# A change to a kernel

A Trainium2 kernel in Tile for eight cores. Each change is traced through the code before it is run; then its result is given, and at the end why.

## The inputs

From the reference program:

~~~python
kernel_name = 'mk_early_fusion_d1_tok_img768_r4_66c0dc'
~~~

The reference program's inputs, by name, type and shape, before any split over the cores:

~~~text
x: bfloat16 [16, 3, 128, 128]
txt: bfloat16 [16, 32, 192]
L0_tok_conv_w: bfloat16 [192, 3, 16, 16]
L0_tok_conv_b: bfloat16 [192]
L0_tok_wq: bfloat16 [192, 192]
L0_tok_bq: bfloat16 [192]
L0_tok_wk: bfloat16 [192, 192]
L0_tok_bk: bfloat16 [192]
L0_tok_wv: bfloat16 [192, 192]
L0_tok_bv: bfloat16 [192]
L0_tok_wo: bfloat16 [192, 192]
L0_tok_bo: bfloat16 [192]
L0_attn_W_in: bfloat16 [192, 768]
L0_attn_conv_w: bfloat16 [4, 1, 384]
L0_attn_conv_b: bfloat16 [384]
L0_attn_W_x: bfloat16 [384, 80]
L0_attn_W_dt: bfloat16 [48, 384]
L0_attn_b_dt: bfloat16 [384]
L0_attn_A_log: bfloat16 [384, 16]
L0_attn_D_param: bfloat16 [384]
L0_attn_W_out: bfloat16 [384, 192]
L0_ffn_w_in: bfloat16 [1024, 192]
L0_ffn_g_in: bfloat16 [192]
L0_ffn_w_out: bfloat16 [192, 512]
L0_ffn_g_out: bfloat16 [512]
~~~

## The kernel

This version passes the check below.

~~~python
import numpy as np
import ml_dtypes
from concourse import mybir
_C8 = ("core_a", "core_b", "hbm")
BF = mybir.dt.bfloat16
F16 = mybir.dt.float16
F32 = mybir.dt.float32
AF = mybir.ActivationFunctionType
ALU = mybir.AluOpType
AX = mybir.AxisListType
LN_EPS = 1e-5
RMS_EPS = 1e-6
Q_EPS = 1e-5
ROUND_M = 12582912.0
A_LOG_MAX = 78.0
NEG_LN_EPS = 27.631021115928547
def input_shard_spec():
    return {
        "x": (_C8, None, None, None),
        "txt": (_C8, None, None),
    }
def bc(ap, axis, n):
    a = ap.unsqueeze(axis)
    sh = list(a.shape)
    sh[axis] = n
    return a.broadcast_to(sh)
def _consts():
    p = np.arange(128)
    ident = (p[:, None] == p[None, :]).astype(np.float32)
    m32 = np.zeros((128, 32), np.float32)
    m32[:96] = ((p[:96, None] % 32) == p[None, :32])
    uinc = np.zeros((128, 96), np.float32)
    uinc[:96] = (p[:96, None] <= p[None, :96])
    return np.concatenate([ident, m32, uinc], axis=1).astype(ml_dtypes.bfloat16)
def kernel(tc, ins, outs):
    nc = tc.nc
    V, S, G, T, SY = nc.vector, nc.scalar, nc.gpsimd, nc.tensor, nc.sync
    out = outs[0]
    cst_d = nc.inline_tensor(_consts(), name="cst_tab")
    from contextlib import ExitStack
    with ExitStack() as es:
        W = es.enter_context(tc.sbuf_pool(name="w", bufs=1))
        R2 = es.enter_context(tc.sbuf_pool(name="r2", bufs=2))
        P = es.enter_context(tc.psum_pool(name="ps", bufs=1))
        def bank(shape, dt=F32):
            return P.tile(shape, dt, name="pS", tag="pS", bufs=3)
        def bank2(shape, dt=F32):
            return P.tile(shape, dt, name="pC", tag="pC", bufs=2)
        def ybank(shape, dt=F32):
            return P.tile(shape, dt, name="pY", tag="pY", bufs=1)
        def wt(name, shape, dt=BF):
            return W.tile(shape, dt, name=name)
        def warm(n, rhs, alloc=ybank):
            wp = alloc([128, 512])
            for _ in range(n):
                T.matmul(wp[:], rhs[:, 0:128], rhs[:, 0:512], start=True, stop=True)
        sched = ExitStack()
        sched.enter_context(tc.manual_schedule())
        Wdt = wt("Wdt", [96, 384])
        Vbd_f = wt("warmw", [128, 512])
        V.memset(Vbd_f[:], 0.0)
        V.memset(Wdt[:], 0.0)
        xin = wt("xin", [96, 1024])
        SY.dma_start(out=xin[:], in_=ins["x"].rearrange("b c (r y) w -> (b c r) (y w)", y=8))
        cst = wt("cst", [128, 256])
        SY.dma_start(out=cst[:], in_=cst_d[:, :])
        ident = cst[:, 0:128]
        m32 = cst[0:96, 128:160]
        uinc = cst[0:96, 160:256]
        cw = wt("cw", [96, 2, 768])
        cwv = ins["L0_tok_conv_w"].rearrange("(t p) c y x -> p t (c y x)", p=96)
        for hf in range(2):
            SY.dma_start(out=cw[:, :, 384 * hf:384 * hf + 384], in_=cwv[:, :, 384 * hf:384 * hf + 384])
        wnat = wt("wnat", [96, 4, 2, 192])
        for i, k in enumerate(("wq", "wk", "wv", "wo")):
            SY.dma_start(out=wnat[:, i], in_=ins["L0_tok_" + k].rearrange("(t p) i -> p t i", p=96))
        Win = wt("Win", [128, 768])
        WinB = wt("WinB", [128, 768])
        SY.dma_start(out=Win[:], in_=ins["L0_attn_W_in"][0:128])
        cwb = wt("cwb", [128, 4, 384])
        SY.dma_start(out=cwb[:], in_=ins["L0_attn_conv_w"].rearrange("k u d -> (u k) d").partition_broadcast(128))
        SY.dma_start(out=WinB[0:64], in_=ins["L0_attn_W_in"][128:192])
        SY.dma_start(out=WinB[64:128, 0:384], in_=ins["L0_attn_W_in"][128:192, 0:384])
        Wx = wt("Wx", [128, 3, 80])
        SY.dma_start(out=Wx[:], in_=ins["L0_attn_W_x"].rearrange("(t p) o -> p t o", p=128))
        SY.dma_start(out=Wdt[0:48, :], in_=ins["L0_attn_W_dt"][:, :])
        SY.dma_start(out=Wdt[48:49, :], in_=ins["L0_attn_b_dt"].rearrange("(o d) -> o d", o=1))
        Dv = wt("Dv", [128, 3])
        SY.dma_start(out=Dv[:], in_=ins["L0_attn_D_param"].rearrange("(t p) -> p t", p=128))
        fin = wt("fin", [128, 8, 192])
        SY.dma_start(out=fin[:], in_=ins["L0_ffn_w_in"].rearrange("(p t) i -> p t i", p=128))
        fout = wt("fout", [96, 2, 512])
        SY.dma_start(out=fout[:], in_=ins["L0_ffn_w_out"].rearrange("(t p) i -> p t i", p=96))
        Wout = wt("Wout", [128, 3, 192])
        SY.dma_start(out=Wout[:], in_=ins["L0_attn_W_out"].rearrange("(t p) o -> p t o", p=128))
        gin = wt("gin", [96, 192])
        SY.dma_start(out=gin[:], in_=ins["L0_ffn_g_in"][:].partition_broadcast(96))
        gout = wt("gout", [96, 512])
        SY.dma_start(out=gout[:], in_=ins["L0_ffn_g_out"][:].partition_broadcast(96))
        wqT = wt("wqT", [97, 2, 12, 32])
        wkT = wt("wkT", [97, 2, 12, 32])
        wvT = wt("wvT", [97, 2, 192])
        woT = wt("woT", [97, 2, 192])
        V.memset(wqT[:], 0.0)
        V.memset(wkT[:], 0.0)
        cb = wt("cb", [96, 2])
        G.dma_start(out=cb[:], in_=ins["L0_tok_conv_b"].rearrange("(t p) -> p t", p=96))
        alog = wt("alog", [96, 12, 16])
        G.dma_start(out=wqT[96:97, 0, :, 0:16], in_=ins["L0_tok_bq"].rearrange("(o h d) -> o h d", o=1, d=16))
        G.dma_start(out=wkT[96:97, 0, :, 0:16], in_=ins["L0_tok_bk"].rearrange("(o h d) -> o h d", o=1, d=16))
        G.dma_start(out=wvT[96:97, 0, :], in_=ins["L0_tok_bv"].rearrange("(o i) -> o i", o=1))
        for g in range(3):
            G.dma_start(out=alog[32 * g:32 * g + 32], in_=ins["L0_attn_A_log"].rearrange("(k d) n -> d k n", d=32))
        G.dma_start(out=woT[96:97, 0, :], in_=ins["L0_tok_bo"].rearrange("(o i) -> o i", o=1))
        alT = wt("alT", [128, 3, 16])
        G.dma_start(out=alT[:], in_=ins["L0_attn_A_log"].rearrange("(t p) n -> p t n", p=128))
        H = wt("H", [96, 2, 192], F32)
        txt = wt("txt", [96, 2, 192])
        G.dma_start(out=txt[64:96], in_=ins["txt"].rearrange("b l e -> l b e"))
        W4 = wt("W4", [128, 4, 384])
        W4B = wt("W4B", [128, 2, 384])
        cbd = wt("cbd", [128, 3], F32)
        G.dma_start(out=cbd[:], in_=ins["L0_attn_conv_b"].rearrange("(t p) -> p t", p=128))
        tT = wt("tT", [97, 2, 128])
        aoT = wt("aoT", [97, 2, 128])
        V.memset(tT[96:97, 0, :], 1.0)
        V.memset(aoT[96:97, 0, :], 1.0)
        Vbd = wt("Vbd", [128, 2, 2, 3, 128])
        V.memset(Vbd[:], 0.0)
        ones = wt("ones", [128, 128], F32)
        V.memset(ones[:], 1.0)
        mhalf = wt("mhalf", [128, 2], F32)
        V.memset(mhalf[:], -0.5)
        m1536 = wt("m1536", [128, 1], F32)
        V.memset(m1536[:], 1536.0)
        mone = wt("mone", [128, 1], F32)
        V.memset(mone[:], -1.0)
        half = wt("half", [128, 1], F32)
        V.memset(half[:], 0.5)
        sgb = wt("sgb", [128, 1], F32)
        V.memset(sgb[:], -NEG_LN_EPS)
        uexc = wt("uexc", [96, 96], F32)
        G.affine_select(out=uexc[:], in_=ones[0:96, 0:96], pattern=[[-1, 96]], compare_op=ALU.is_gt, fill=0.0, base=0, channel_multiplier=1)
        xnT = wt("xnT", [128, 2, 99])
        xnTB = wt("xnTB", [128, 2, 99])
        G.memset(xnT[:, :, 0:3], 0.0)
        G.memset(xnTB[:, :, 0:3], 0.0)
        dtrT = wt("dtrT", [96, 192])
        G.memset(dtrT[:], 1.0)
        warm(6, Vbd_f)
        xp = wt("xp", [96, 8, 8, 16])
        xin4 = xin.rearrange("p (y w x) -> p w y x", y=8, w=8)
        XT = wt("XT", [128, 8, 96])
        xt_ps = [bank([128, 4, 96], BF), bank([128, 4, 96], BF)]
        for hf in range(2):
            V.tensor_copy(out=xp[:, 4 * hf:4 * hf + 4], in_=xin4[:, 4 * hf:4 * hf + 4])
        for hf in range(2):
            for w in range(4):
                T.transpose(xt_ps[hf][:, w, :], xp[:, 4 * hf + w].rearrange("p y x -> p (y x)"), ident[0:96, 0:96])
            (S.copy if hf else V.tensor_copy)(out=XT[:, 4 * hf:4 * hf + 4], in_=xt_ps[hf][:])
        WcT = wt("WcT", [128, 6, 192])
        for hf in range(2):
            cps = (bank2([128, 2, 2, 96], BF), bank([128, 1, 2, 96], BF))
            for kk in range(3):
                for t in range(2):
                    T.transpose(cps[kk // 2][:, kk % 2, t], cw[:, t, 384 * hf + 128 * kk:384 * hf + 128 * kk + 128], ident[0:96, 0:96])
            for c, n, cp in ((V.tensor_copy, 2, cps[0]), (S.copy, 1, cps[1])):
                k0 = 3 * hf + 2 * (n == 1)
                c(out=WcT[:, k0:k0 + n, :], in_=cp.rearrange("p k t e -> p k (t e)"))
        def watt(i, wT):
            wps = bank([96, 2, 192], BF)
            for ti in range(2):
                for to in range(2):
                    T.transpose(wps[:, ti, 96 * to:96 * to + 96], wnat[:, i, to, 96 * ti:96 * ti + 96], ident[0:96, 0:96])
            if i < 2:
                dst, src = wT[0:96, :, :, 0:16], wps.rearrange("p k (h d) -> p k h d", d=16)
            else:
                dst, src = wT[0:96], wps[:]
            return lambda: (S.copy if i == 3 else V.tensor_copy)(out=dst, in_=src)
        XTv = XT.rearrange("p w (b c h f) -> p c f b h w", b=2, c=3, h=8)
        t_pss = [ybank([96, 128]), bank([96, 128])]
        def conv(hf):
            for t in range(2):
                for k in range(3 * hf, 3 * hf + 3):
                    T.matmul(t_pss[t].rearrange("p (b h w) -> p b h w", b=2, h=8), WcT[:, k, 96 * t:96 * t + 96], XTv[:, k // 2, k % 2], start=k == 0, stop=k == 5)
        wt0 = watt(0, wqT)
        conv(0)
        wt0()
        wt1 = watt(1, wkT)
        conv(1)
        wt1()
        S.activation(out=tT[0:96, 0], in_=t_pss[0][:], func=AF.Identity, bias=cb[:, 0:1])
        V.tensor_scalar(out=tT[0:96, 1], in0=t_pss[1][:], scalar1=cb[:, 1:2], scalar2=None, op0=ALU.add)
        watt(2, wvT)()
        watt(3, woT)()
        qT = wt("qT", [128, 3, 128])
        kT = wt("kT", [128, 3, 128])
        for wT, dst, eng in ((wqT, qT, 0), (wkT, kT, 1)):
            qps = bank([128, 3, 128])
            wv_ = wT.rearrange("p k h d -> p k (h d)")
            for t in range(3):
                T.matmul(qps[:, t], wv_[0:97, 0, 128 * t:128 * t + 128], tT[0:97, 0], start=True, stop=False)
                T.matmul(qps[:, t], wv_[0:96, 1, 128 * t:128 * t + 128], tT[0:96, 1], start=False, stop=True)
            (V.tensor_copy if eng else S.copy)(out=dst[:], in_=qps[:])
        def w4(k):
            V.tensor_tensor(out=W4[:, k], in0=Win[:, 0:384], in1=cwb[:, k], op=ALU.mult)
        def w4b(u):
            p = slice(64 * u, 64 * u + 64)
            V.tensor_tensor(out=W4B[p], in0=bc(WinB[p, 0:384], 1, 2), in1=cwb[p, u:4:2], op=ALU.mult)
        w4(0)
        Abd = wt("Abd", [96, 12, 16, 32])
        def abd(q, eng=G):
            eng.tensor_tensor(out=Abd[:, q], in0=bc(Asp[:, 16 * q:16 * q + 16], 2, 32), in1=bc(m32, 1, 16), op=ALU.mult)
        Ae = wt("Ae", [96, 192], F32)
        Asp = wt("Asp", [96, 192])
        Ap = wt("Ap", [128, 3, 16], F32)
        G.tensor_scalar(out=Ae[:], in0=alog.rearrange("p k n -> p (k n)"), scalar1=A_LOG_MAX, scalar2=None, op0=ALU.min)
        vps = bank([128, 2, 192])
        for b in range(2):
            for u in range(2):
                o = vps[64 * u:64 * u + 64, b]
                T.matmul(o, tT[0:97, 0, 64 * b:64 * b + 64], wvT[0:97, 0], start=True, stop=False, tile_position=(0, 64 * u))
                T.matmul(o, tT[0:96, 1, 64 * b:64 * b + 64], wvT[0:96, 1], start=False, stop=True, tile_position=(0, 64 * u))
        sc = [bank2([128, 2, 512]), bank2([128, 2, 512])]
        for h4 in range(4):
            for t in range(3):
                for b in range(2):
                    T.matmul(sc[h4 // 2][64 * b:64 * b + 64, h4 % 2, 64 * t:64 * t + 64],
                             qT[32 * h4:32 * h4 + 16, t, 64 * b:64 * b + 64],
                             kT[32 * h4:32 * h4 + 16, t, 64 * b:64 * b + 64], start=True, stop=True,
                             tile_position=(32 * h4, 64 * b))
        for u in range(2):
            src = vps[64 * u:64 * u + 64].rearrange("p b (j z) -> p b j z", z=32)[:, :, :, 16 * u:16 * u + 16]
            dst = Vbd[64 * u:64 * u + 64].rearrange("p b t c z -> p b (t c) z")[:, :, :, 16 * u:16 * u + 16]
            S.copy(out=dst, in_=src)
        A = wt("A", [128, 12, 64])
        Av = A.rearrange("p (t h) m -> p h t m", h=4)
        rsf = wt("rsf", [128, 12], F32)
        rse = wt("rse", [128, 12, 16])
        rsv = rsf.rearrange("p (t h) -> p h t", h=4)
        AT = wt("AT", [128, 6, 128])
        S.activation(out=Ae[:], in_=Ae[:], func=AF.Exp)
        G.tensor_copy(out=Asp[:], in_=Ae[:])
        G.tensor_tensor(out=Asp[64:96], in0=Ae[64:96], in1=Asp[64:96], op=ALU.subtract)
        G.tensor_copy(out=H[64:96], in_=txt[64:96])
        abd(0)
        abd(1)
        G.tensor_scalar(out=Ap[:], in0=alT[:], scalar1=A_LOG_MAX, scalar2=None, op0=ALU.min)
        for q in range(2, 4):
            abd(q)
        scv = [sc[g][:, :, 0:192].rearrange("p i (t m) -> p i t m", m=64) for g in range(2)]
        mx = [R2.tile([128, 2, 3], F32, name="mx") for g in range(2)]
        for g in range(2):
            V.tensor_reduce(out=mx[g][:], in_=scv[g], axis=AX.X, op=ALU.max)
        for g in range(2):
            sub = R2.tile([128, 2, 3, 64], F32, name="sub")
            V.tensor_tensor(out=sub[:], in0=scv[g], in1=bc(mx[g][:], 3, 64), op=ALU.subtract)
            S.activation(out=Av[:, 2 * g:2 * g + 2], in_=sub[:], func=AF.Exp, scale=0.25)
        warm(7, Vbd_f)
        for g in range(2):
            tp = bank([128, 3, 128], BF)
            for t in range(3):
                T.transpose(tp[:, t], A[:, 4 * t + 2 * g:4 * t + 2 * g + 2].rearrange("p h m -> p (h m)"), ident)
            ATv = AT.rearrange("p (t g) n -> p g t n", g=2)
            S.copy(out=ATv[:, g], in_=tp[:])
            warm(1 + 2 * g, Vbd_f)
            V.tensor_reduce(out=rsv[:, 2 * g:2 * g + 2], in_=Av[:, 2 * g:2 * g + 2], axis=AX.X, op=ALU.add)
        V.reciprocal(out=rsf[:], in_=rsf[:])
        V.tensor_copy(out=rse[:], in_=bc(rsf[:], 2, 16))
        st = wt("st", [96, 2, 6], F32)
        for b in range(2):
            V.bn_stats(out=st[64:96, b], in_=H[64:96, b])
        rps = bank([96, 2, 128])
        for t in range(2):
            T.matmul(rps[:, t], rse[:, 6 * t:6 * t + 6].rearrange("p h d -> p (h d)"), ident, start=True, stop=True)
        rsT = wt("rsT", [96, 2, 128], F32)
        S.copy(out=rsT[:], in_=rps[:])
        aps = ybank([96, 2, 128])
        for t in range(2):
            for b in range(2):
                vg = Vbd[:, b, t].rearrange("p c z -> p (c z)")
                for c in range(3):
                    T.matmul(aps[:, t, 64 * b:64 * b + 64], vg[:, 96 * c:96 * c + 96], AT[:, 3 * t + c, 64 * b:64 * b + 64], start=c == 0, stop=c == 2)
        V.tensor_tensor(out=aoT[0:96], in0=aps[:], in1=rsT[:], op=ALU.mult)
        S.activation(out=Ap[:], in_=Ap[:], func=AF.Exp)
        w4(1)
        w4(2)
        warm(2, Vbd_f, bank2)
        hps = [bank([64, 192]), bank([64, 192])]
        for b in range(2):
            T.matmul(hps[b][:], aoT[0:97, 0, 64 * b:64 * b + 64], woT[0:97, 0], start=True, stop=False)
            T.matmul(hps[b][:], aoT[0:96, 1, 64 * b:64 * b + 64], woT[0:96, 1], start=False, stop=True)
        for b in range(2):
            V.bn_stats(out=st[0:64, b], in_=hps[b][:])
            S.copy(out=H[0:64, b], in_=hps[b][:])
        S.preload_act_table(AF.Silu)
        Hp = wt("Hp", [96, 2, 192], F32)
        for j in range(3):
            SY.dma_start(out=Hp[32 * j:32 * j + 32], in_=H.rearrange("(p j) b e -> j p b e", j=3)[j])
        mv = wt("mv", [96, 2, 2], F32)
        ve = wt("ve", [96, 2], F32)
        rstd = wt("rstd", [96, 2], F32)
        for b in range(2):
            V.bn_aggr(out=mv[:, b], in_=st[:, b])
        for b in range(2):
            V.tensor_scalar(out=ve[:, b:b + 1], in0=mv[:, b, 1:2], scalar1=LN_EPS, scalar2=None, op0=ALU.add)
            G.tensor_tensor(out=rstd[:, b:b + 1], in0=ve[:, b:b + 1], in1=mhalf[0:96, 0:1], op=ALU.pow)
        for q in range(4, 10):
            abd(q)
        asum = {}
        def absum(nm, src, np_):
            a_ = wt("as_" + nm, [np_, 1], F32)
            jk = R2.tile([np_, src.shape[1] * src.shape[2]], BF, name="u1", bufs=1)
            S.activation(out=jk[:], in_=src.rearrange("p a b -> p (a b)"), func=AF.Abs, accum_out=a_[:])
            asum[nm] = a_
        absum("in", fin, 128)
        w4(3)
        w4b(0)
        warm(8, Vbd_f)
        xn = wt("xn", [96, 2, 192])
        xps = bank([128, 2, 2, 96], BF)
        for b in range(2):
            V.tensor_scalar(out=xn[:, b], in0=H[:, b], scalar1=mv[:, b, 0:1], scalar2=rstd[:, b:b + 1], op0=ALU.subtract, op1=ALU.mult)
            T.transpose(xps[:, 0, b], xn[:, b, 0:128], ident[0:96, 0:96])
            for u in range(2):
                T.transpose(xps[64 * u:64 * u + 64, 1, b], xn[:, b, 128:192], ident[0:96, 0:96], tile_position=(0, 64 * u))
        w4b(1)
        warm(1, Vbd_f)
        V.tensor_copy(out=xnT[:, :, 3:99], in_=xps[:, 0])
        for u in range(2):
            V.tensor_copy(out=xnTB[64 * u:64 * u + 64, :, 3 - u:99 - u], in_=xps[64 * u:64 * u + 64, 1])
        absum("out", fout, 96)
        uT = wt("uT", [128, 3, 192])
        for t in range(3):
            ups = bank([128, 192]) if t else bank2([128, 192])
            uv = ups.rearrange("p (b l) -> p b l", b=2)
            for k in range(4):
                T.matmul(uv, W4[:, k, 128 * t:128 * t + 128], xnT[:, :, k:k + 96], start=k == 0, stop=False)
            for k in range(2):
                T.matmul(uv, W4B[:, k, 128 * t:128 * t + 128], xnTB[:, :, 2 * k:2 * k + 96], start=False, stop=k == 1)
            S.activation(out=uT[:, t], in_=ups[:], func=AF.Silu, bias=cbd[:, t:t + 1])
            if t == 0:
                mp = ybank([128, 2])
                T.matmul(mp[:, 0:1], ones[:], asum["in"][:], start=True, stop=True)
        tern = {}
        tspec = {"in": (0, fin, 128, 1536, 1024 * 192), "out": (1, fout, 96, 1024, 512 * 192)}
        wss = {}
        def wmean(nm):
            mi, src, np_, n, cnt = tspec[nm]
            ws = wt("ws_" + nm, [128, 1], F32)
            V.tensor_scalar(out=ws[:], in0=mp[:, mi:mi + 1], scalar1=1.0 / cnt, scalar2=Q_EPS, op0=ALU.mult, op1=ALU.max)
            wss[nm] = ws
        def ternary(nm):
            mi, src, np_, n, cnt = tspec[nm]
            sv = src.rearrange("p a b -> p (a b)")
            ws = wss[nm]
            u1 = R2.tile([np_, n], BF, name="u1", bufs=1)
            u2 = R2.tile([np_, n], BF, name="u2", bufs=1)
            V.tensor_scalar(out=u1[:], in0=sv, scalar1=2.0, scalar2=ws[0:np_, :], op0=ALU.mult, op1=ALU.is_gt)
            V.tensor_scalar(out=u2[:], in0=sv, scalar1=-2.0, scalar2=ws[0:np_, :], op0=ALU.mult, op1=ALU.is_gt)
            tern[nm] = (u1, u2, ws)
        def wscale(nm, eng=V):
            u1, u2, ws = tern[nm]
            np_, n = tspec[nm][2:4]
            tq = wt("tq_" + nm, [np_, n])
            eng.tensor_tensor(out=tq[:], in0=u1[:], in1=u2[:], op=ALU.subtract)
            wq_ = wt("wq_" + nm, [128, 1], F32)
            eng.tensor_scalar(out=wq_[:], in0=ws[:], scalar1=Q_EPS, scalar2=0.0, op0=ALU.mult, op1=ALU.add)
            wsq[nm] = wq_
            tern[nm] = (tq, ws)
        ident16 = wt("ident16", [96, 96], F16)
        wsq = {}
        abd(10, V)
        abd(11, V)
        wmean("in")
        ternary("in")
        mp = ybank([128, 2])
        T.matmul(mp[:, 1:2], ones[0:96, :], asum["out"][:], start=True, stop=True)
        dps = bank([48, 192])
        for t in range(3):
            T.matmul(dps[:], Wx[:, t, 0:48], uT[:, t], start=t == 0, stop=t == 2)
        V.tensor_copy(out=dtrT[0:48], in_=dps[:])
        wmean("out")
        ctp = bank([16, 192])
        for t in range(3):
            T.matmul(ctp[:], Wx[:, t, 64:80], uT[:, t], start=t == 0, stop=t == 2)
        CT = wt("CT", [16, 192])
        V.tensor_scalar(out=CT[:], in0=ctp[:], scalar1=1e12, scalar2=None, op0=ALU.mult)
        bdC = wt("bdC", [16, 16, 192])
        def mk_bdc(b, n0=0, n1=16):
            G.affine_select(out=bdC[:, n0:n1, 96 * b:96 * b + 96], in_=bc(CT[:, 96 * b:96 * b + 96], 1, n1 - n0), pattern=[[1, n1 - n0], [0, 96]],
                            compare_op=ALU.is_equal, fill=0.0, base=n0, channel_multiplier=-1)
        mk_bdc(0)
        wscale("in")
        ternary("out")
        delta = wt("delta", [96, 2, 384], F32)
        for b in range(2):
            zps = bank([96, 384])
            T.matmul(zps[:], dtrT[:, 96 * b:96 * b + 96], Wdt[:], start=True, stop=True)
            S.activation(out=delta[:, b], in_=zps[:], func=AF.Softplus)
        S.preload_act_table(AF.Sigmoid)
        rtp = [ybank([128, 192]), bank2([128, 2, 192])]
        rts = [rtp[0][:], rtp[1][:, 0], rtp[1][:, 1]]
        RTf = wt("RTf", [128, 3, 192], F32)
        for b, t in ((0, 0), (1, 0), (0, 1), (0, 2), (1, 1), (1, 2)):
            T.matmul(rts[t][:, 96 * b:96 * b + 96], delta[:, b, 128 * t:128 * t + 128], uexc[:], start=True, stop=True)
        btp = bank([16, 192])
        for t in range(3):
            T.matmul(btp[:], Wx[:, t, 48:64], uT[:, t], start=t == 0, stop=t == 2)
        BT = wt("BT", [16, 192])
        gps = bank2([128, 4, 256])
        for t in range(3):
            gv = gps[:, t, 0:192].rearrange("p (b l) -> p b l", b=2)
            c = slice(384 + 128 * t, 512 + 128 * t)
            T.matmul(gv, Win[:, c], xnT[:, :, 3:99], start=True, stop=False)
            T.matmul(gv, WinB[0:64, c], xnTB[0:64, :, 3:99], start=False, stop=True)
        V.tensor_copy(out=RTf[:, 0], in_=rts[0])
        Rh = wt("Rh", [128, 3, 192])
        Rl = wt("Rl", [128, 3, 192])
        R3 = wt("R3", [96, 4, 3, 192])
        Gt = wt("Gt", [128, 3, 16, 192])
        w = wt("w", [96, 2, 384])
        UBC = wt("UBC", [96, 2, 16, 96])
        sg = wt("sgr", [128, 3, 192])
        rT = wt("rT", [128, 3, 192])
        def s2(h):
            dt, n0 = h // 2, 8 * (h % 2)
            na, npl = (2, 1) if h == 0 else (0, 3) if h in (2, 4, 5) else (0, 4)
            S2 = R2.tile([128, 8, 192], F32, name="S2")
            nd = 8 - na - npl
            a0, a1, a2 = n0 + na, n0 + na + npl, n0 + 8
            V.tensor_tensor(out=S2[:, na + npl:], in0=bc(RTf[:, dt], 1, nd), in1=bc(Ap[:, dt, a1:a2], 2, 192), op=ALU.mult)
            G.tensor_tensor(out=S2[:, na:na + npl], in0=bc(RTf[:, dt], 1, npl), in1=bc(Ap[:, dt, a0:a1], 2, 192), op=ALU.mult)
            for n in range(n0, n0 + na):
                S.activation(out=Gt[:, dt, n], in_=rts[0], func=AF.Sigmoid, scale=Ap[:, dt, n:n + 1], bias=sgb[:])
            if h == 0:
                S.copy(out=RTf[:, 1:3], in_=rtp[1][:])
            S.activation(out=Gt[:, dt, a0:a2], in_=S2[:, na:], func=AF.Sigmoid, bias=sgb[:])
        def wmul(b):
            utp = bank([96, 384], BF)
            for t in range(3):
                T.transpose(utp[:, 128 * t:128 * t + 128], uT[:, t, 96 * b:96 * b + 96], ident)
            V.tensor_tensor(out=w[:, b], in0=delta[:, b], in1=utp[:], op=ALU.mult)
        def ubc(b, q):
            op_ = bank2([96, 2, 512])
            for i in range(2):
                n0 = 8 * q + 4 * i
                T.matmul(op_[:, i, 0:384].rearrange("p (n l) -> p n l", l=96), BT[:, 96 * b:96 * b + 96], bdC[:, n0:n0 + 4, 96 * b:96 * b + 96], start=True, stop=True)
            ev = lambda: V.tensor_tensor(out=UBC[:, b, 8 * q:8 * q + 8].rearrange("p (i n) l -> p i n l", i=2), in0=op_[:, :, 0:384].rearrange("p i (n l) -> p i n l", l=96),
                                         in1=bc(bc(uinc, 1, 4), 1, 2), op=ALU.mult)
            return ev
        def r3(g, src):
            for j in range(4):
                SY.dma_start(out=R3[32 * g:32 * g + 32, j], in_=src[32 * j:32 * j + 32])
        finT = wt("finT", [96, 2, 8, 128])
        def fin_t(kt, alloc):
            tq = tern["in"][0].rearrange("p (t i) -> p t i", t=8)
            fp = alloc([96, 8, 128], BF)
            for t in range(8):
                T.transpose(fp[:, t], tq[:, t, 96 * kt:96 * kt + 96], ident)
            V.tensor_copy(out=finT[:, kt], in_=fp[:])
        def ubc1(n0, nn, alloc):
            op_ = alloc([96, nn // 4, 512])
            for k in range(nn // 4):
                T.matmul(op_[:, k, 0:384], BT[:, 96:192], bdC[:, n0 + 4 * k:n0 + 4 * k + 4, 96:192], start=True, stop=True)
            return lambda: V.tensor_tensor(out=UBC[:, 1, n0:n0 + nn].rearrange("p (k n) l -> p k n l", n=4), in0=op_[:, :, 0:384].rearrange("p k (n l) -> p k n l", n=4),
                                           in1=bc(bc(uinc, 1, 4), 1, nn // 4), op=ALU.mult)
        s2(0)
        s2(1)
        V.tensor_copy(out=Rh[:], in_=RTf[:])
        r3(0, Rh)
        r3(2, Rh)
        s2(2)
        V.tensor_tensor(out=Rl[:], in0=RTf[:], in1=Rh[:], op=ALU.subtract)
        r3(1, Rl)
        S.activation(out=sg[:], in_=gps[:, 0:3, 0:192], func=AF.Sigmoid)
        s2(3)
        V.tensor_copy(out=BT[:], in_=btp[:])
        wmul(0)
        s2(4)
        mk_bdc(1, 0, 8)
        V.tensor_tensor(out=rT[:], in0=gps[:, 0:3, 0:192], in1=sg[:], op=ALU.mult)
        s2(5)
        mk_bdc(1, 8, 16)
        fin_t(0, ybank)
        wmul(1)
        G.tensor_copy(out=ident16[:], in_=ident[0:96, 0:96])
        ident32 = wt("ident32", [96, 96], F32)
        G.tensor_copy(out=ident32[:], in_=ident[0:96, 0:96])
        u00 = ubc(0, 0)
        u10, u11 = ubc1(0, 4, bank), ubc1(4, 4, bank)
        u01 = ubc(0, 1)
        u10()
        u11()
        u00()
        wscale("out", G)
        diagD = wt("diagD", [128, 3, 128])
        h1 = wt("h1", [96, 2, 192], F32)
        yg = wt("yg", [128, 2, 3, 96])
        units = [(b, dg) for b in range(2) for dg in range(3)]
        Vts, Xts, Pts, cps_, yps = {}, {}, {}, {}, {}
        def s_mm(i, kk):
            b, dg = units[i]
            if kk == 0:
                Pts[i] = R2.tile([96, 16, 128], BF, name="Pt")
            sp = bank([96, 16, 32])
            T.matmul(sp.rearrange("p n d -> p (n d)"), R3[:, kk, dg, 96 * b:96 * b + 96], Abd[:, 4 * dg + kk].rearrange("p n d -> p (n d)"), start=True, stop=True)
            S.activation(out=Pts[i][:, :, 32 * kk:32 * kk + 32], in_=sp[:], func=AF.Exp, scale=-1.0)
        def v_mul(i, split=0):
            b, dg = units[i]
            nv = 13
            Vt = R2.tile([96, nv, 128], BF, name="Vt")
            Vp = R2.tile([96, 16 - nv, 128], BF, name="Vp")
            Vts[i] = lambda n: Vt[:, n] if n < nv else Vp[:, n - nv]
            if split:
                Vq = R2.tile([96, split, 128], BF, name="u1", bufs=1)
                Vts[i] = lambda n: Vq[:, n] if n < split else Vt[:, n] if n < nv else Vp[:, n - nv]
                parts = ((V, 0, split, Vq[:]), (V, split, nv, Vt[:, split:]), (G, nv, 16, Vp[:]))
            else:
                parts = ((V, 0, nv, Vt[:]), (G, nv, 16, Vp[:]))
            for eng, n0, n1, d in parts:
                eng.tensor_tensor(out=d, in0=Pts[i][:, n0:n1], in1=bc(w[:, b, 128 * dg:128 * dg + 128], 1, n1 - n0), op=ALU.mult)
        def cum(i, q, evac=False):
            b, dg = units[i]
            cp = bank2([128, 2, 512])
            cps_[i, q] = cp
            for n in range(8):
                T.matmul(cp[:, n // 4, 96 * (n % 4):96 * (n % 4) + 96], Vts[i](8 * q + n), UBC[:, b, 8 * q + n], start=True, stop=True)
            if q and not evac:
                return
            cb_ = R2.tile([128, 2, 384], BF, name="cb_", tag="S2" if (i, q) == (5, 0) else "cb_")
            S.copy(out=cb_[:], in_=cp[:, :, 0:384])
            cps_[i, q + 2] = cb_
        def x_mul(i, part=None):
            b, dg = units[i]
            if i not in Xts:
                Xts[i] = R2.tile([128, 16, 96], BF, name="Xt")
            Xt = Xts[i]
            for q in part or ((0, 1) if (i, 3) in cps_ else (1, 0)):
                src = cps_[i, q + 2][:] if (i, q + 2) in cps_ else cps_[i, q][:, :, 0:384]
                V.tensor_tensor(out=Xt[:, 8 * q:8 * q + 8].rearrange("p (i n) l -> p i n l", i=2), in0=src.rearrange("p i (n l) -> p i n l", l=96),
                                in1=Gt[:, dg, 8 * q:8 * q + 8, 96 * b:96 * b + 96].rearrange("p (i n) l -> p i n l", i=2), op=ALU.mult)
        def y_acc(i, between=lambda: None):
            b, dg = units[i]
            yp = bank([128, 96]) if i >= 3 else ybank([128, 96])
            yps[i] = yp
            T.matmul(yp[:], diagD[:, dg], uT[:, dg, 96 * b:96 * b + 96], start=True, stop=False)
            order = (*range(16),) if (i, 3) in cps_ else (*range(8, 16), *range(8))
            for n in order:
                if n == order[8]:
                    between()
                T.matmul(yp[:], ident, Xts[i][:, n], start=False, stop=n == order[-1])
        def gate(i):
            b, dg = units[i]
            V.tensor_tensor(out=yg[:, b, dg].rearrange("d (j p) -> d p j", j=3), in0=yps[i].rearrange("d (p j) -> d p j", j=3),
                            in1=rT[:, dg, 96 * b:96 * b + 96].rearrange("d (p j) -> d p j", j=3), op=ALU.mult)
        def resid(b):
            h1p = h1ps[b] = ybank([96, 192])
            T.matmul(h1p[:], ident32[:], Hp[:, b], start=True, stop=False)
            def rest():
                for dg in range(3):
                    T.matmul(h1p[:], yg[:, b, dg], Wout[:, dg], start=False, stop=dg == 2)
            return rest
        h1ps = [None, None]
        foutT = wt("foutT", [128, 4, 192])
        u01()
        fin_t(1, ybank)
        s_mm(0, 0)
        s_mm(0, 1)
        s_mm(0, 2)
        warm(2, Vbd_f, bank2)
        def small(nm):
            return R2.tile([96, 1], F32, name=nm)
        def fout_t():
            tq = tern["out"][0].rearrange("p (t i) -> p t i", t=2)
            fp = bank2([128, 4, 2, 96], BF)
            for k in range(4):
                for t in range(2):
                    T.transpose(fp[:, k, t], tq[:, t, 128 * k:128 * k + 128], ident[0:96, 0:96])
            S.copy(out=foutT[:], in_=fp.rearrange("p k t o -> p k (t o)"))
        class Ffn:
            def __init__(f, b):
                f.b = b
            def bn(f):
                f.st = R2.tile([96, 6], F32, name="st2")
                V.bn_stats(out=f.st[:], in_=f.src())
            def src(f):
                return h1ps[1][:] if f.b else h1[:, 0]
            def keep(f):
                S.copy(out=h1[:, f.b], in_=h1ps[f.b][:])
            def aggr(f):
                f.m2 = R2.tile([96, 2], F32, name="m2")
                V.bn_aggr(out=f.m2[:], in_=f.st[:])
            def inv(f, ek, ws, tag):
                k = small("kw" + tag)
                G.tensor_tensor(out=k[:], in0=ek, in1=mone[0:96], op=ALU.pow)
                G.tensor_tensor(out=k[:], in0=k[:], in1=ws[0:96], op=ALU.mult)
                return k
            def v(f):
                f.kv = small("kv")
                G.tensor_scalar(out=f.kv[:], in0=f.m2[:, 1:2], scalar1=(1.0 + RMS_EPS) * Q_EPS ** 2, scalar2=RMS_EPS * LN_EPS * Q_EPS ** 2, op0=ALU.mult, op1=ALU.add)
                G.tensor_tensor(out=f.kv[:], in0=f.kv[:], in1=half[0:96], op=ALU.pow)
                f.kw = f.inv(f.kv[:], wsq["in"], "a")
            def y1(f):
                f.y = R2.tile([96, 192], F32, name="y1")
                V.scalar_tensor_tensor(out=f.y[:], in0=f.src(), scalar=f.m2[:, 0:1], in1=gin[:], op0=ALU.subtract, op1=ALU.mult)
            def red(f, eng=V):
                f.my = small("my")
                V.tensor_reduce(out=f.my[:], in_=f.y[:], axis=AX.X, op=ALU.max, apply_absolute_value=True)
            def ac_(f, tag="a"):
                ac = f.ac = small("ac" + tag)
                V.tensor_scalar(out=ac[:], in0=f.my[:], scalar1=f.kv[:], scalar2=1.0 / 127.0, op0=ALU.max, op1=ALU.mult)
                f.scl = small("scl" + tag)
                G.tensor_tensor(out=f.scl[:], in0=ac[:], in1=f.kw[:], op=ALU.mult)
            def rc_(f):
                f.rc = small("rc")
                V.reciprocal(out=f.rc[:], in_=f.ac[:])
            def quant(f, n=192, tag="a", act=False):
                f.q = R2.tile([96, n], F16, name="q" + tag)
                if act:
                    S.activation(out=f.q[:], in_=f.y[:], func=AF.Identity, scale=f.rc[:], bias=m1536[0:96])
                else:
                    V.tensor_scalar(out=f.q[:], in0=f.y[:], scalar1=f.rc[:], scalar2=1536.0, op0=ALU.mult, op1=ALU.add)
            def tr(f):
                f.qp = bank([96, 2, 96], F16)
                for t in range(2):
                    T.transpose(f.qp[:, t], f.q[:, 96 * t:96 * t + 96], ident16[0:96, 0:96])
            def evac(f):
                f.qT = R2.tile([96, 2, 96], BF, name="qT1")
                V.tensor_scalar(out=f.qT[:], in0=f.qp[:], scalar1=1536.0, scalar2=127.0, op0=ALU.subtract, op1=ALU.min)
            def mm(f, o, ps):
                for kt in range(2):
                    T.matmul(ps.rearrange("p (q t) -> p t q", t=8), f.qT[:, kt], finT[:, kt, :, 64 * o:64 * o + 64], start=kt == 0, stop=kt == 1)
            def mmg(f):
                f.gps = bank2([96, 512])
                f.mm(1, f.gps)
            def mmu(f):
                f.ups = bank([96, 512])
                f.mm(0, f.ups)
            def silu(f):
                f.sgl = R2.tile([96, 512], F32, name="sgl", tag="Pt")
                S.activation(out=f.sgl[:], in_=f.gps[:], func=AF.Silu, scale=f.scl[:])
            def y2(f):
                f.yy = R2.tile([96, 512], F32, name="y2", tag="Vt")
                V.scalar_tensor_tensor(out=f.yy[:], in0=f.ups[:], scalar=f.scl[:], in1=f.sgl[:], op0=ALU.mult, op1=ALU.mult)
            def sqr(f):
                f.sq = R2.tile([96, 512], BF, name="sq")
                f.ss = small("ss")
                S.activation(out=f.sq[:], in_=f.yy[:], func=AF.Square, accum_out=f.ss[:])
            def y3(f, eng=V):
                f.y = R2.tile([96, 512], F32, name="y3", tag="S2")
                eng.tensor_tensor(out=f.y[:], in0=f.yy[:], in1=gout[:], op=ALU.mult)
            def k2(f):
                f.kv = small("k2")
                G.tensor_scalar(out=f.kv[:], in0=f.ss[:], scalar1=Q_EPS ** 2 / 512, scalar2=RMS_EPS * Q_EPS ** 2, op0=ALU.mult, op1=ALU.add)
                G.tensor_tensor(out=f.kv[:], in0=f.kv[:], in1=half[0:96], op=ALU.pow)
            def kw2(f):
                f.kw = f.inv(f.kv[:], wsq["out"], "b")
            def tr2(f):
                f.qp = bank([128, 4, 96], F16)
                for t in range(4):
                    T.transpose(f.qp[:, t], f.q[:, 128 * t:128 * t + 128], ident16[0:96, 0:96])
            def evac2(f):
                f.qT = R2.tile([128, 4, 96], BF, name="qT2")
                V.tensor_scalar(out=f.qT[:], in0=f.qp[:], scalar1=1536.0, scalar2=127.0, op0=ALU.subtract, op1=ALU.min)
            def mm2(f):
                f.o2 = bank([96, 192])
                for t in range(4):
                    T.matmul(f.o2[:], f.qT[:, t], foutT[:, t], start=t == 0, stop=t == 3)
            def mine(f):
                V.scalar_tensor_tensor(out=mine[:, f.b], in0=f.o2[:], scalar=f.scl[:], in1=h1[:, f.b], op0=ALU.mult, op1=ALU.add)
            def send(f):
                inc = 0
                for j in range(3):
                    inc += recvs.remote_dma_broadcast_einops(every[:, f.b, :, j], mine[32 * j:32 * j + 32, f.b], remote_sem=recvs.sems[f.b], repeat="R p f -> S p R f")
                recvs.wait_inc(recvs.sems[f.b], inc, acquire=[every[:, f.b]])
        mine = wt("mine", [96, 2, 192])
        every = wt("every", [32, 2, 8, 3, 192])
        recvs = es.enter_context(tc.collective(replica_groups=[list(range(8))], shared_outs=[every[:, 0], every[:, 1]], sems=2))
        f0, f1 = Ffn(0), Ffn(1)
        for i in range(-1, 4):
            if 0 <= i - 1:
                cum(i - 1, 0)
            if 0 < i + 1:
                s_mm(i + 1, 0)
            if 0 <= i - 1:
                cum(i - 1, 1)
            if 0 < i + 1:
                s_mm(i + 1, 1)
                if i == 0:
                    warm(2, Vbd_f)
                    u2, u3 = ubc1(8, 4, bank2), ubc1(12, 4, ybank)
                s_mm(i + 1, 2)
            if 0 <= i - 2:
                y_acc(i - 2)
            s_mm(i + 1, 3)
            if 0 <= i:
                v_mul(i)
            if i == 0:
                for t in range(3):
                    G.tensor_scalar(out=diagD[:, t], in0=ident, scalar1=Dv[:, t:t + 1], scalar2=0.0, op0=ALU.mult, op1=ALU.add)
            if i == 0:
                u2()
                u3()
            if 0 <= i - 1:
                x_mul(i - 1)
            if 0 <= i - 2:
                gate(i - 2)
        cum(3, 0)
        s_mm(5, 0)
        cum(3, 1)
        s_mm(5, 1)
        s_mm(5, 2)
        y_acc(2)
        v_mul(4)
        x_mul(3, (1,))
        gate(2)
        s_mm(5, 3)
        x_mul(3, (0,))
        cum(4, 0)
        cum(4, 1, True)
        v_mul(5, 8)
        y_acc(3)
        cum(5, 0)
        cum(5, 1, True)
        S.preload_act_table(AF.Silu)
        r0 = bank([96, 192])
        for dg in range(3):
            T.matmul(r0[:], yg[:, 0, dg], Wout[:, dg], start=dg == 0, stop=dg == 2)
        x_mul(4, (0,))
        gate(3)
        x_mul(4, (1,))
        y_acc(4)
        r1 = resid(1)
        V.tensor_tensor(out=h1[:, 0], in0=r0[:], in1=Hp[:, 0], op=ALU.add)
        x_mul(5, (0,))
        f0.bn()
        x_mul(5, (1,))
        f0.aggr()
        f0.v()
        f0.y1()
        gate(4)
        y_acc(5)
        gate(5)
        f0.red()
        r1()
        f0.ac_()
        f1.bn()
        f0.rc_()
        f1.aggr()
        f0.quant()
        f1.v()
        f1.y1()
        warm(2, Vbd_f, bank2)
        f0.tr()
        fout_t()
        f1.red()
        f0.evac()
        f0.mmg()
        f0.mmu()
        f0.silu()
        f1.ac_()
        f1.rc_()
        f1.quant()
        f1.keep()
        f1.tr()
        f1.evac()
        f1.mmg()
        f1.mmu()
        f0.y2()
        f0.sqr()
        f1.silu()
        f0.y3()
        f0.k2()
        f0.red()
        f1.y2()
        f1.sqr()
        f0.kw2()
        f1.k2()
        f0.ac_("b")
        f1.y3()
        f0.rc_()
        f0.quant(512, "b", True)
        warm(9, Vbd_f, bank2)
        f0.tr2()
        f1.red()
        f1.kw2()
        f1.ac_("b")
        f1.rc_()
        f1.quant(512, "b")
        f0.evac2()
        f1.tr2()
        f0.mm2()
        f1.evac2()
        f1.mm2()
        f0.mine()
        f0.send()
        f1.mine()
        f1.send()
        sched.close()
        for b in (0, 1):
            for h in range(2):
                (S if h else SY).dma_start(out=out[8 * h + b:8 * h + b + 7:2].rearrange("r (p j) e -> p r (j e)", j=3), in_=every[:, b, 4 * h:4 * h + 4].rearrange("p r j e -> p r (j e)"))
~~~

## The check

Each version is built for the chip and then run in the instruction-level simulator with its race detector on. The run must end, and the outputs must be finite and agree with the reference within bounds. A version can fail by a data race, a semaphore race, a deadlock, NaN or inf, wrong values, a read of memory that it has not written, or a refusal by the build. The simulator fills memory that was never written with NaN and refuses most reads of bytes that still belong to an earlier tile. Tile gives a tile its slot at its first write; tiles of one tag take their slots in the order in which the code first writes them, while other ready work may be reordered; a deadlock over slots is found when the kernel is built.

## Change 1, to the kernel above

~~~diff
--- before.py
+++ after.py
@@ -646,14 +646,13 @@
             def sqr(f):
                 f.sq = R2.tile([96, 512], BF, name="sq")
                 f.ss = small("ss")
-                S.activation(out=f.sq[:], in_=f.yy[:], func=AF.Square, accum_out=f.ss[:])
+                S.activation(out=f.sq[:], in_=f.yy[:], func=AF.Square, scale=Q_EPS * 512 ** -0.5, accum_out=f.ss[:])
             def y3(f, eng=V):
                 f.y = R2.tile([96, 512], F32, name="y3", tag="S2")
                 eng.tensor_tensor(out=f.y[:], in0=f.yy[:], in1=gout[:], op=ALU.mult)
             def k2(f):
                 f.kv = small("k2")
-                G.tensor_scalar(out=f.kv[:], in0=f.ss[:], scalar1=Q_EPS ** 2 / 512, scalar2=RMS_EPS * Q_EPS ** 2, op0=ALU.mult, op1=ALU.add)
-                G.tensor_tensor(out=f.kv[:], in0=f.kv[:], in1=half[0:96], op=ALU.pow)
+                G.tensor_scalar(out=f.kv[:], in0=f.ss[:], scalar1=RMS_EPS * Q_EPS ** 2, scalar2=0.5, op0=ALU.add, op1=ALU.pow)
             def kw2(f):
                 f.kw = f.inv(f.kv[:], wsq["out"], "b")
             def tr2(f):
@@ -754,8 +753,8 @@
         warm(2, Vbd_f, bank2)
         f0.tr()
         fout_t()
+        f0.evac()
         f1.red()
-        f0.evac()
         f0.mmg()
         f0.mmu()
         f0.silu()
~~~

### Trace

1. Hunks in order.
 - `sqr`: the Square activation gains `scale=Q_EPS * 512 ** -0.5`. It touches `f.yy` (tag Vt), `f.sq` [96,512] bf16 and `f.ss` [96,1] fp32.
 - `k2`: two GpSimd instructions become one `tensor_scalar` with `op0=add, op1=pow`. It touches `f.ss`, `f.kv` (tag `k2`); the read of `half` is gone here.
 - Tail order: `f0.evac()` now precedes `f1.red()`, both VectorE. It touches `f0.qp` (tag pS), `qT1` and `my`.

2. Is the algebra kept? Before, `ss = Σyy²` and `kv = (ss·Q_EPS²/512 + RMS_EPS·Q_EPS²)^0.5`. Now each element is (1e-5 · 0.04419 · yy)² = (4.419e-7·yy)² = 1.953e-13·yy². Q_EPS²/512 is 1e-10/512 = 1.953e-13, so the new `ss` already holds the mean term. Adding 1e-16 and raising to 0.5 gives the same `kv`, apart from rounding.

3. Does anything else read `f.ss` or `f.sq` and expect the old size? `f.ss` appears only in `sqr` and `k2`; `f.sq` is written and never read. Both `f0` and `f1` run the same two methods, so no instance mixes scales.

4. Can the smaller squares be lost? `f.scl` is ac·kw, with `kw = wsq["in"]/kv`. The Q_EPS in `wsq` cancels the one in `kv`, so `yy` is at ordinary FFN scale. For yy = 1 the square is 2e-13; for yy = 0.01 it is 2e-17; for yy = 1e-6 it is 2e-25, all far above the fp32 normal minimum of about 1.2e-38. The bf16 junk output has the same exponent range. The Trainium skill's page on ScalarE activation tables says the accumulator output adds the fp32 results, so bf16 rounding of `f.sq` does not enter `f.ss`. The sum is at least 0, so the pow base is at least 1e-16 and no NaN arises; `kv` is at least 1e-8, so the later pow of -1 in `inv` is at most 1e8.

5. Is the activation legal? A float scale without a bias is the form `out = func(scale * in + bias)` allows. Shapes stay [96,512] to [96,512] plus [96,1]. Square is listed among the cheap functions with a 1 ULP budget, and the function used is unchanged, so the table choice is unchanged too.

6. Is the new GpSimd instruction legal? Input `f.ss` and output `f.kv` are fp32 SBUF tiles [96,1], neither in PSUM. Two immediates with two arithmetic ops is the form of `G.tensor_scalar(... op0=ALU.mult, op1=ALU.add)` in `v`. `ALU.pow` on GpSimd appears in `G.tensor_tensor(... in1=half[0:96], op=ALU.pow)`. The Trainium skill does not say whether pow is allowed as the second op of a GpSimd `tensor_scalar`; the printed lines show pow on that engine and two-op immediates on that engine, but never together. This leaves a build-refusal possibility, with nothing that shows one.

7. Does removing an instruction remove a needed wait? The removed one read `f.kv` just written by the same engine; that dependency is gone with it. The remaining edges are ScalarE `f.ss` to GpSimd `k2`, and `k2` to `kw2` (`inv` reads `ek`) and to VectorE `ac_` (`scalar1=f.kv[:]`). Tile tracks these through the tile accesses. `half` is still written by its memset and read in `v`.

8. Can `f0.evac` before `f1.red` block? VectorE order is now `f1.y1`, `f0.evac`, `f1.red`. `f0.evac` waits for the two transposes of `f0.tr`, which need `f0.q` from `f0.quant`, earlier on VectorE, and `ident16`, written long before. TensorE runs the bank2 warm, `f0.tr`, then `fout_t`; none waits on `f1.red`. `f0.tr` needs a pS slot whose earlier readers, such as `gate(3)`, `gate(4)`, `gate(5)` and the `h1` add, are all ahead of `f0.evac` on VectorE. No cycle forms.

9. Do tag orders shift? `my` is first written by `f0.red`, then `f1.red`, as before; `qT1` by `f0.evac`, then `f1.evac`. `f1.red` reads `f1.y`, in the second `y1` slot, untouched between. `f1.my` is written before `f1.ac_()`, which still follows. Freeing `f0.qp` earlier only releases its bank sooner, and `f0.mmg` gets its `qT` earlier.

10. Weighing: the arithmetic is equivalent, the reorder closes on program order, and no tile grows. The riskiest new access is the `add`, `pow` instruction on `f.ss`; its values close by the 1e-16 floor and its engine by the existing GpSimd pow. A pass is forecast, with a build refusal as the leading alternative.

Verdict before the run: it passes the check (chance of passing: 82 in 100).

### Result

The version was refused by the build.

~~~text
AssertionError: tensor_scalar on nc.gpsimd: op0=add and op1=pow must each be one of bypass, add, subtract, mult, max, min, is_equal, is_gt, is_ge, is_le, is_lt, the Pool engine's TENSOR_SCALAR op set (neuron-cc: NCC_IXCG966 "Instruction engine check failed (Pool)"; a bit-vector op pair is a Vector-engine-only form there, NCC_IBIR766). not_equal and the bit-vector ops run on nc.vector.tensor_scalar; divide, pow, mod and abs_max on neither engine's tensor_scalar
~~~

## Why change 1 failed

Another version passed the same check. Against the failing version:

~~~diff
--- before.py
+++ after.py
@@ -646,13 +646,14 @@
             def sqr(f):
                 f.sq = R2.tile([96, 512], BF, name="sq")
                 f.ss = small("ss")
-                S.activation(out=f.sq[:], in_=f.yy[:], func=AF.Square, scale=Q_EPS * 512 ** -0.5, accum_out=f.ss[:])
+                S.activation(out=f.sq[:], in_=f.yy[:], func=AF.Square, accum_out=f.ss[:])
             def y3(f, eng=V):
                 f.y = R2.tile([96, 512], F32, name="y3", tag="S2")
                 eng.tensor_tensor(out=f.y[:], in0=f.yy[:], in1=gout[:], op=ALU.mult)
             def k2(f):
                 f.kv = small("k2")
-                G.tensor_scalar(out=f.kv[:], in0=f.ss[:], scalar1=RMS_EPS * Q_EPS ** 2, scalar2=0.5, op0=ALU.add, op1=ALU.pow)
+                (G if f.b else V).tensor_scalar(out=f.kv[:], in0=f.ss[:], scalar1=Q_EPS ** 2 / 512, scalar2=RMS_EPS * Q_EPS ** 2, op0=ALU.mult, op1=ALU.add)
+                G.tensor_tensor(out=f.kv[:], in0=f.kv[:], in1=half[0:96], op=ALU.pow)
             def kw2(f):
                 f.kw = f.inv(f.kv[:], wsq["out"], "b")
             def tr2(f):
~~~

The refusal comes from `k2`: `G.tensor_scalar(out=f.kv[:], in0=f.ss[:], scalar1=RMS_EPS * Q_EPS ** 2, scalar2=0.5, op0=ALU.add, op1=ALU.pow)`. The message states the deciding rule: on `nc.gpsimd` both ops of a `tensor_scalar` must come from bypass, add, subtract, mult, max, min and five comparisons. `add` is in that set and `pow` is not, so the assertion fires when the instruction is issued, during the build. The message names the pair `op0=add and op1=pow`, and only this line in the kernel has it. It adds that `pow` runs on neither engine's `tensor_scalar`, so naming `V` would not have helped.

In the repair's change to `k2`, `op0=ALU.mult, op1=ALU.add` returns, both inside the set, and the root moves back to `G.tensor_tensor(... in1=half[0:96], op=ALU.pow)`, where the exponent is a tensor operand. That cures the cause. Its other change removes `scale=Q_EPS * 512 ** -0.5` from `sqr`, because the restored `mult` by `Q_EPS ** 2 / 512` supplies the same factor; keeping both would apply it twice. The choice `(G if f.b else V)` is not needed against this message, since mult and add are in the Pool set.

On a chip. The build refuses this version, so no program exists and nothing reaches a chip.

The trace in hindsight. Steps 6 and 10 went wrong. Step 6 saw the right instruction and noted that pow and two-op immediates are "never together" on GpSimd, but step 10 then closed the engine question "by the existing GpSimd pow". That pow is a `tensor_tensor`, a different instruction with its own op set, so it vouches for nothing in `tensor_scalar`.

The printed code gave a hint. `v` and the old `k2` each spend a `tensor_scalar` with mult and add, then a separate `tensor_tensor` against a constant tile such as `half`, and `inv` uses `mone` for its power. `rstd` does the same with `mhalf`: an add as `tensor_scalar`, then pow as `tensor_tensor`. No `tensor_scalar` in the kernel before the change uses pow at all. Tiles that hold nothing but an exponent suggest the immediate form was not available, though they do not prove it.

The arithmetic of steps 2 to 4 recounts correctly: (1e-5 · 0.04419)² is 1.953e-13.

To carry over. When a change folds a `tensor_tensor` op into the second op of a GpSimd `tensor_scalar`, check that op against the op set of `tensor_scalar` itself; its use on the same engine in another instruction does not show it is legal, and `pow` is not.
